# A change to a kernel

A Trainium2 kernel in raw Bass for eight cores. Each change is traced through the code before it is run; then its result is given, and at the end why.

## The inputs

The reference program's inputs, by name, type and shape, before any split over the cores:

~~~text
L0_attn_x: float32 [4, 2048, 2048]
L0_attn_Wq: float32 [2048, 1024]
L0_attn_Wk: float32 [2048, 1024]
L0_attn_Wkg1: float32 [2048, 16]
L0_attn_Wkg2: float32 [16, 1024]
L0_attn_bkg2: float32 [1024]
L0_attn_Wv: float32 [2048, 2048]
L0_attn_Wg: float32 [2048, 2048]
L0_attn_bg: float32 [2048]
L0_attn_Wo: float32 [2048, 2048]
L0_ffn_w_gate: float32 [8192, 2048]
L0_ffn_w_up: float32 [8192, 2048]
L0_ffn_w_down: float32 [2048, 8192]
~~~

## The kernel

This version passes the check below. Parts that the changes do not touch are left out, as marked.

~~~python
import contextlib
import numpy as np
import concourse.bass as bass
import concourse.mybir as mybir
from concourse.bass_utils import run_bass_kernel_spmd
F32 = mybir.dt.float32
BF16 = mybir.dt.bfloat16
# ... lines 8 to 13 stand in the diff
D = 2048
H = 8
DV = 256
CH = 128
TOK = 1024
NCH = TOK // CH
GA = 512
CPG = GA // CH
NG = TOK // GA
I8 = 8192
EPS = 1e-5
LN16 = float(np.log(16.0))
CW2 = float(1.0 / np.sqrt(2048.0))
CW8 = float(1.0 / np.sqrt(8192.0))
def hadamard(n):
    h = np.array([[1.0]], np.float32)
    while h.shape[0] < n:
        h = np.block([[h, h], [h, -h]])
    return np.ascontiguousarray(h, np.float32)
def tile_cols(w, m=128):
    di, no = w.shape
    t = w.reshape(di // 128, 128, no // m, m).transpose(2, 1, 0, 3)
    return np.ascontiguousarray(t.reshape(no // m * 128, di // 128 * m))
HS = 0.125
# ... lines 38 to 44 stand in the diff
    def __call__(self, instr, sem=None):
        sem = self.sem if sem is None else sem
        self.n[sem.name] = self.n.get(sem.name, 0) + 1
        self.last = (sem, self.n[sem.name])
        instr.then_inc(sem, 1)
        return self.last
    def wait(self):
        if self.last:
            self.h.wait_ge(*self.last)
    def need(self, tok):
        if tok and self.met.get(tok[0].name, 0) < tok[1]:
            self.met[tok[0].name] = tok[1]
            self.h.wait_ge(*tok)
def gate_up_order():
    alone, both = list(range(NS)), list(range(NS, 64))
    steps = [("g", oc, (0,)) for oc in alone] + [("g", oc, (0, 1)) for oc in both]
    for i, b in enumerate(both):
        steps.append(("u", b, (0, 1)))
        steps += [("u", a, (0,)) for a in alone if a * len(both) // NS == i]
    steps.append(("g", 0, (1,)))
    for oc in alone[1:]:
        steps += [("g", oc, (1,)), ("u", oc - 1, (1,))]
    return steps + [("u", NS - 1, (1,))]
STEPS_GU = gate_up_order()
NGU = len(STEPS_GU)
DN1, DNJ, LAST = NGU + 48, NGU + 96, NGU + 106
NSTEP = NGU + 112
def unit_table():
    table, k = [], 0
    for kind, oc, grps in STEPS_GU:
        table.append([(k + i, g) for i, g in enumerate(grps)])
        k += len(grps)
    return table, k
UNITS, NUNIT = unit_table()
LAST_UNIT = [max(k for us in UNITS for k, g in us if g == gg) for gg in range(2)]
# ... lines 80 to 86 stand in the diff
        self.job, self.of, self.stored, self.nstore, self.nload = None, None, False, 0, 0
class Early:
    def __init__(self, what):
        self.what, self.job, self.stored, self.nstore = what, None, True, 0
class Job:
    def __init__(self, n, what, entry, pos, eng, count, slot, prev):
        self.n, self.what, self.entry, self.pos = n, what, entry, pos
        self.eng, self.count, self.slot, self.prev, self.early = eng, count, slot, prev, None
        self.nth = prev.nth + 1 if prev else 1
        self.col = 64 * (what[0] == "u") + what[1]
def entry_table():
    ents, at_step, jobs, first = [], [], [], {}
    count, last, turn = {"a": 0, "v": 0, "t": 0}, {}, [0]
    sums = iter([(kind, i) for kind in "gud" for i in range(64)])
    sums_left = {"g": 64, "u": 64, "d": 64}
    JOB, COPY, EARLY = 3.35, 0.84, 16
    def add_job(what, entry, eng, slots):
# ... lines 104 to 106 left out
        jobs.append(Job(len(jobs), what, entry, entry.i if entry else len(ents) - 1, eng, count[eng],
                        slot, last.get(slot)))
        last[slot] = jobs[-1]
# ... lines 110 to 113 left out
    def add_early(what, slots):
        first[what] = Early(what)
        add_job(what, None, "t", slots)
        jobs[-1].early, first[what].job = first[what], jobs[-1]
    def add(what, step, slots):
        e = Entry(len(ents), what, step)
        ents.append(e)
        if what in first:
            e.of = first[what]
            e.of.stored = True
        else:
            first[what] = e
# ... lines 126 to 128 left out
    for eng in SUMS_ATT:
        add_sum(eng, (0, 1, 2))
    pe, dma, nd, sd = 0.0, 0.0, 0, None
    for s, (kind, oc, grps) in enumerate(STEPS_GU):
        slots = (0, 1, 2, 3, 4, 5) if 5 <= s < FIRST_C - 2 else (0, 1, 2)
        if FIRST_C - 2 <= s < FIRST_C + 24:
            slots = (0, 1, 2, 4, 5) if s < FIRST_C + 8 else (0, 1, 2, 5)
# ... lines 136 to 142 stand in the diff
            if sums_left["u"] and (dma + JOB <= pe or sums_left["u"] > FIRST_UP - 6 - s):
                add_sum("a", slots)
                dma += JOB
            elif sums_left["d"] and not sums_left["u"] and dma + JOB <= pe:
                add_sum("a", slots)
                dma += JOB
                sd = s
            elif nd < EARLY and sd and not sums_left["d"] and s > sd + 3 and dma + JOB + COPY <= pe:
                add_early(("d", 3 * nd), slots)
                nd += 1
                dma += JOB + COPY
# ... lines 154 to 156 left out
    for s in range(112):
        at_step.append(add(("d", s % 48 if s < 96 else s - 48), NGU + s, (0, 1, 2, 7)))
# ... lines 159 to 172 left out
SUMS, FJOBS = JOBS[:len(SUMS_ATT)], JOBS[len(SUMS_ATT):]
def sums_done(kind, eng):
    return max([j.count for j in JOBS if j.eng == eng != "t" and
                "gud".index(j.what[0]) <= "gud".index(kind)], default=0)
def upto(step):
    return ENT_AT[min(step + (3 if step >= 10 else 2), NSTEP - 1)].i + 1
# ... lines 179 to 183 left out
STEP_SUM = [None] + [1 + max(s for s in range(NGU) for j in jobs_of_step(s)
                             if j.eng != "t" and j.what[0] == kind) for kind in "ud"]
for m in (1, 2):
    assert min(s for s in range(NSTEP) for j in jobs_of_step(s)
               if j.what[0] == "gud"[m] and j.eng == "t") > STEP_SUM[m] + 1
class Transform:
    def __init__(self, n, nq, rot, t_had, vfree, afree, base, prep=None, lag=1):
        self.n, self.nq = n, nq
        self.t_stats, self.t_xh, self.t_tr = prep or ([], [], [])
        self.had = [t_had + q for q in range(nq)]
        self.out = [nq + q if q < rot else q - rot for q in range(nq)]
        free = [x for x in range(nq + 4) if x not in self.out]
        free = sorted(free, key=lambda x: (x < nq, x)) if rot < nq else free
        spare, self.M, self.A = free[0], free[1], free[2:4]
        idx, self.pairs = list(self.out), []
        def rec(lo, m):
            nonlocal spare
# ... lines 201 to 204 left out
            for i in range(m // 2):
                a, b = lo + i, lo + m // 2 + i
                sa, sb = idx[a], idx[b]
                self.pairs.append((sa, sb, spare, lo + m - 1, m == nq))
                idx[a], spare = spare, sa
        rec(0, nq)
        self.idx, self.spare = idx, spare
        self.finals = [x for p in self.pairs if p[4] for x in (p[2], p[1])]
        self.free = [spare, self.M] + self.A
        self.b_hb, self.b_fw, self.b_ab, self.b_mx, self.b_bc, self.b_q = base
        np_, na = len(self.pairs), nq
        self.t_pair, self.t_abs, self.t_max = [None] * np_, [None] * na, [None] * na
        t, ip, ia, im, vb, ab = t_had, 0, 0, 1, 0.0, 0.0
        while im < na:
            vb, ab = vfree(t) + min(vb, 0.0), afree(t) + min(ab, 0.0)
            while ip < np_ and vb > 0 and self.had[self.pairs[ip][3]] + lag <= t:
                self.t_pair[ip] = t
                ip, vb = ip + 1, vb - 2.6
            while im < na and vb > 0 and self.t_abs[im] is not None and self.t_abs[im] < t:
                self.t_max[im] = t
                im, vb = im + 1, vb - 1.3
            while ia < na and ab > 0:
# ... lines 227 to 229 left out
                if ia >= 2 and self.t_max[max(1, ia - 2)] is None:
                    break
                self.t_abs[ia] = t
                ia, ab = ia + 1, ab - 2.0
            t += 1
        self.t_fold = t
        self.t_col = t + 2
        self.t_bc = t + 3
        t = t + 3
        self.t_q, self.t_qc = [], []
        vb, ab = vfree(t), afree(t)
        while len(self.t_qc) < nq:
            while len(self.t_q) < nq and vb > 0 and (len(self.t_q) < 4 or
                                                     len(self.t_qc) > len(self.t_q) - 4):
                self.t_q.append(t)
                vb -= 2.4
            while len(self.t_qc) < len(self.t_q) and ab > 0 and self.t_q[len(self.t_qc)] <= t:
                self.t_qc.append(t)
                ab -= 2.0
# ... lines 249 to 264 stand in the diff
def wo_order(G, u):
    if G:
        return u % 4, u // 4
    return (u // 4, u % 4) if u < 8 else (2 + u % 2, (u - 8) // 2)
RU, B4, n_ru, n_b4 = {}, {}, 0, 0
for d in range(5):
# ... lines 271 to 285 left out
def build():
    nc = bass.Bass("TRN2", target_bir_lowering=False)
    din = lambda name, shape: nc.dram_tensor(name, shape, F32, kind="ExternalInput").ap()
    x_own = din("x_own", [TOK, D])
    x_pre = din("x_pre", [TOK, D])
    wq = din("wq", [1024, D])
    wk = din("wk", [2 * 128, 16 * 512])
    wkg2 = din("wkg2", [65, 1024])
    wv = din("wv", [4 * 128, 16 * 512])
    wg = din("wg", [1024, 4096])
    wo = din("wo", [4 * 128, 16 * 512])
    wgt = din("wgt", [I8, D])
# ... lines 298 to 319 stand in the diff
    rstdo = RA("rstdo", [128, 2 * NCH], F32)
    bst = RA("bst", [128, CPG, 24], F32)
    mv = RA("mv", [128, CPG, 2], F32)
    rstd = RA("rstd", [128, CPG], F32)
# ... lines 324 to 335 stand in the diff
        nc.const_aps.register(F32, float(np.float32(v)), cst_t[:, i:i + 1])
        nc.const_aps.register(F32, float(v), cst_t[:, i:i + 1])
    BASE = (nc.sbuf_base + 31) // 32 * 32
    KB = 1024
    O_X, O_R, O_P0, O_K, O_Q0, O_Q1 = 0, 32 * KB, 64 * KB, 96 * KB, 128 * KB, 144 * KB
    O_W, O_M = 160 * KB, 184 * KB
# ... lines 342 to 344 left out
    P2 = [AT("P2_0", [128, 64, 512], FP16, O_P0), AT("P2_1", [128, 64, 512], FP16, O_X)]
    x_res = AT("x_res", [128, NCH, D], BF16, O_X)
    xq = [AT(f"xq{g}", [128, 16, 512], BF16, (O_Q0, O_Q1)[g]) for g in range(2)]
    wfb = [AT(f"wfb{i}", [128, D], F32, off) for i, off in enumerate(
# ... lines 349 to 351 left out
    sig_scr = [AT(f"sig_scr{i}", [128, 512], FP16, O_M + (8 + i) * KB) for i in range(4)]
# ... lines 353 to 356 left out
    UL = AT("UL", [128, 256], FP16, O_P0)
# ... lines 358 to 363 left out
    gk = [AT(f"gk{i}", [128, 1024], FP16, O_M + (8 + 2 * i) * KB) for i in range(2)]
    dec = [AT(f"dec{i}", [128, 512], BF16, O_P0 + (1 + i) * KB) for i in range(6)]
    wk_f = [AT(f"wk_f{i}", [128, 4, 512], F32, off + 8 * KB * (i % 3))
            for i, off in enumerate([O_P0 + 8 * KB] * 3 + [O_W] * 3)]
# ... lines 368 to 377 left out
    o_h = AT("o_h", [128, H, NCH, DV], FP16, O_K)
    wq_s = [AT(f"wq_s{i}", [128, 16, 128], BF16, O_Q0 + 4 * KB * i) for i in range(4)]
    gkln = AT("gkln", [128, 1024], FP16, O_Q1)
# ... lines 381 to 383 left out
    rmask = AT("rmask", [128, NCH, CH], FP16, O_Q1 + 10 * KB)
    wv_s = [AT(f"wv_s{i}", [128, 16, 2 * DV], BF16, off)
            for i, off in enumerate((O_X, O_Q0 + 4 * KB, O_P0, O_X))]
# ... lines 387 to 394 left out
    a_t = [AT(f"a_t{c}", [128, D], FP16, O_M + 4 * KB * c) for c in range(CPG)]
    ps = [top.enter_context(nc.psum_tensor(f"ps{i}", [128, 512], F32)) for i in range(8)]
    psb = [t[:].bitcast(BF16) for t in ps]
    psh = [t[:].bitcast(FP16) for t in ps]
    quad = lambda t, q: t[:, 4 * q:4 * q + 4, :].rearrange("p j f -> p (j f)")
    xT_q = [quad(P2[1], 12 + q) for q in range(4)]
    xh = [quad(P2[1], 8 + q) for q in range(4)]
    SLOTS = [xT_q + xh, xT_q + xh] + [
        [quad(P2[g], q) for q in range(16)] + [quad(xq[g], q).bitcast(FP16) for q in range(4)]
        for g in range(2)]
    XQ_DST = [[quad(xq[g], q) for q in range(4)] for g in range(2)] + [
        [SLOTS[2 + g][XF[2 + g].idx[q]].bitcast(BF16) for q in range(16)] for g in range(2)]
    y_t = [[SLOTS[2 + g][XF[2 + g].free[c]] for c in range(CPG)] for g in range(2)]
    late = [SLOTS[2][XF[2].idx[q]] for q in range(16)]
# ... lines 409 to 443 left out
    s_wfl = [SEM(f"wf_loaded{i}") for i in range(8)]
    s_wsc, s_ter = SEM("weight_scaled"), SEM("weight_ternary")
    s_es = {i: SEM(f"early_stored{i}") for i in sorted({j.slot for j in JOBS if j.early})}
    s_st = [SEM(f"tern_stored{i}") for i in range(RING)]
    s_tl = [SEM(f"tern_loaded{i}") for i in range(RING)]
    s_gu, s_gue, s_sig, s_sg = SEM("gu_mm"), SEM("gu_evacuated"), SEM("g_sigmoid"), SEM("g_silu")
# ... lines 450 to 455 stand in the diff
    s_q8, s_xq = SEM("q_int8"), SEM("q_bf16")
    s_fv, s_fr, s_fo = SEM("final_var"), SEM("final_rstd"), SEM("final_sum")
    s_yst = [SEM(f"y_stored{i}") for i in range(2)]
    def used(step):
        if step < NGU:
            return s_gu, UNITS[step][-1][0] + 1
        d = step - NGU
# ... lines 463 to 488 left out
    def copy_of(what):
        kind, i = what
        if kind == "d":
            return tern_d[i * 128:(i + 1) * 128, :]
        r = 2 * i + "gu".index(kind)
        return tern_gu[r * 128:(r + 1) * 128, :]
    def int8_tile(x, i):
        buf = SLOTS[x.n][x.A[i % 4 // 2]].bitcast(I8T)
# ... lines 497 to 510 left out
    def tensor_program(t):
# ... lines 512 to 597 left out
        for q in range(32):
# ... lines 599 to 603 left out
            elif q == 1:
# ... lines 605 to 647 left out
        def bank_free(r):
            if r >= 3:
                t.wait_ge(s_re, r - 2)
            elif r == 0:
# ... lines 652 to 671 left out
        def gates(e, n):
            r, h, oc, half = RU[("g", e, n)], 2 * e + n // 4, n // 2 % 2, n % 2
# ... lines 674 to 676 left out
            for j in range(16):
                mm = t.matmul(out=ps[r % 3][:, 0:512],
                              lhsT=wg_s[h % 2][:, j, oc * 128:(oc + 1) * 128],
# ... lines 680 to 700 left out
        def o_transposes(h, vh):
# ... lines 702 to 704 left out
            for c in range(NCH):
                mm = t.transpose(out=psh[4 + (h >= 6 and vh)][:, c * 128:(c + 1) * 128],
                                 in_=o_h[:, h, c, vh * 128:(vh + 1) * 128], identity=idh_t)
# ... lines 708 to 778 left out
        def weight_sums(n):
            t.wait_ge(s_sr, n + 1)
            t.wait_ge(s_oe, 4 * NCH) if n == 0 else t.wait_ge(s_bcc, 4 if n == 1 or DOWN_FIRST else 5)
            t.matmul(out=ps[7][:, 0:1], lhsT=ones_t, rhs=sred[:, 0:1], start=True,
# ... lines 783 to 785 left out
        def prep_transposes(x, c):
# ... lines 787 to 791 left out
            for half in range(2):
                u = x.n * 24 + 2 * c + half
                if u >= 3:
                    t.wait_ge(s_hbe, u - 2)
                for i in range(8):
                    j = half * 8 + i
                    mm = t.transpose(out=bank16[u % 3][:, i * 128:(i + 1) * 128],
                                     in_=xh[c][:, j * 128:(j + 1) * 128], identity=idh_t)
                mm.then_inc(s_hb, 1)
# ... lines 801 to 810 stand in the diff
                for j in range(4):
                    neg = bin(j & jo).count("1") % 2
                    mm = t.matmul(out=ps[4 + u % 3][:, 0:512],
# ... lines 814 to 819 stand in the diff
                t.wait_ge(s_bcc, x.b_bc)
            t.wait_ge(s_sc2, (1, 1, 3 if DOWN_FIRST else 2, 3)[x.n])
            for c in range(CPG):
                mm = t.transpose(out=max16[:, c * 128:(c + 1) * 128],
                                 in_=SLOTS[x.n][x.M][:, c * 128:(c + 1) * 128], identity=idh_t)
            mm.then_inc(s_mtp, 1)
        def broadcast(x, i):
            diag = SLOTS[x.n][x.M if i else x.spare].bitcast(F32)[:, 512:1024]
            t.wait_ge(s_dg, x.b_bc + i + 1)
            if i:
                t.wait_ge(s_bcc, x.b_bc + i)
# ... lines 831 to 842 stand in the diff
                    broadcast(x, 0)
                if step == x.t_bc + 1 and x.n < 2:
                    broadcast(x, 1)
        def wait_tile(e):
            if e.job is not None:
                t.wait_ge(s_ter, e.job.count)
            else:
                t.wait_ge(s_tl[e.slot], 16 * e.nload)
        def gate_up(step):
            e = ENT_AT[step]
            wait_tile(e)
            for k, g in UNITS[step]:
                t.wait_ge(s_gue, k - 3) if k >= 4 else t.wait_ge(s_we, 29 + k)
# ... lines 856 to 861 left out
        def down_part(step, g, tok, bank):
            k4 = (step - NGU) % 16
            w = tq[ENT_AT[step].slot][:].rearrange("p j c -> p (j c)")
            for kk in range(4):
                mm = t.matmul(out=ps[bank][:, 0:512],
                              lhsT=XQ_DST[2 + g][k4][:, kk * 512 + tok * 128:
                                                     kk * 512 + tok * 128 + 128],
# ... lines 869 to 871 left out
        def down(step):
            b, k4 = (step - NGU) // 16, (step - NGU) % 16
# ... lines 874 to 876 left out
            for g in range(2) if b == 6 else (b // 3,):
                for tok in range(CPG):
                    if k4 == 0 and b == 0:
                        t.wait_ge(s_gue, NUNIT - 3 + tok)
                    elif k4 == 0 and b != 3:
                        t.wait_ge(s_dev, 4 * (0, 0, 1, 2, 2, 3, 4 + g)[b] + tok + 1)
                    mm = down_part(step, g, tok, tok + 4 * (b in (3, 5) or g and b == 6))
# ... lines 884 to 887 left out
        def down_last():
            for g in range(2):
                for tok in range(CPG):
                    for step in range(LAST, NSTEP):
                        if g == 0 and tok == 0:
                            wait_tile(ENT_AT[step])
                        mm = down_part(step, g, tok, 4 * g + tok)
                    mm.then_inc(s_dnb, 1)
        for step in range(WO0 + 4, 0):
# ... lines 897 to 900 left out
        for step in range(LAST):
            beside(step)
            for n in (1, 2):
                if step == STEP_SUM[n] + 1:
                    weight_sums(n)
            gate_up(step) if step < NGU else down(step)
        down_last()
    def vector_program(v):
        own = Own(v, own_v)
        for tile in (t1p[0], t1p[1], t1o):
            v.memset(tile[:], 1.0)
        for i, val in enumerate(CVALS):
# ... lines 913 to 944 left out
        def weight_abs(n):
            for _, j in zip(range(n), sums):
                job_loaded(v, j)
                own(v.tensor_reduce(out=scol[:, j.col:j.col + 1], in_=wfb[j.slot][:], axis=AX.X,
# ... lines 949 to 1026 left out
        def gates(e, n):
            r, h, oc, half = RU[("g", e, n)], 2 * e + n // 4, n // 2 % 2, n % 2
# ... lines 1029 to 1058 left out
        def state(e, c):
            v.wait_ge(s_kv, 7 * e + c + 1)
            for hh in range(2):
                own.need(tok_S.get((e % 2, hh)))
                T, kv, col = T_s[e % 2][:, hh, :], ps[5][:, hh * DV:(hh + 1) * DV], 8 * (2 * e + hh) + c - 1
                if c == 0:
                    i = v.tensor_tensor(out=T, in0=kv, in1=T, op=OP.add)
                else:
                    i = v.scalar_tensor_tensor(out=T, in0=T, scalar=dl[:, col:col + 1], in1=kv,
# ... lines 1068 to 1136 left out
        def x1_sum(G, ci):
            a = a_t[ci % 2 if G else ci]
            v.wait_ge(s_ar, 4 * G + ci + 1)
            tok = own(v.tensor_scalar(out=a[:], in0=a[:], scalar1=mvw[:, ci, 0:1],
                                      scalar2=rstdw[:, ci:ci + 1], op0=OP.subtract, op1=OP.mult))
            v.wait_ge(s_xl[G], 16)
            own.need(tok)
            own(v.tensor_tensor(out=x_res[:, 4 * G + ci, :], in0=x_res[:, 4 * G + ci, :], in1=a[:],
                                op=OP.add), s_x1)
        def weight_sums(n):
# ... lines 1147 to 1151 left out
            own(v.tensor_reduce(out=sred[:, 0:1], in_=scol[:, lo:lo + 64], axis=AX.X, op=OP.add), s_sr)
        def weight_scales(n):
            col = slice(n, n + 1)
            v.wait_ge(s_sm, n + 1)
            own(v.tensor_scalar(out=s_col[:, col], in0=ps[7][:, 0:1], scalar1=1.0 / (D * I8),
                                scalar2=EPS, op0=OP.mult, op1=OP.max))
            own.wait()
            own(v.tensor_scalar(out=s127[:, col], in0=s_col[:, col], scalar1=1.0 / 127.0,
                                scalar2=None, op0=OP.mult, op1=OP.bypass))
            own(v.reciprocal(out=is_col[:, col], in_=s_col[:, col]), s_sc2)
        weight_sums(0)
        bank7, max16 = ps[7], psh[7]
        written = [{} for _ in XF]
        scaled = [None] * len(XF)
# ... lines 1166 to 1191 left out
        def butterfly(x, p):
            sa, sb, sp, quads, final = x.pairs[p]
            S, w = SLOTS[x.n], written[x.n]
            v.wait_ge(s_hbe, x.b_hb + 4 * (quads + 1))
            for slot in (sa, sb, sp):
                own.need(w.get(slot))
            w[sp] = own(v.tensor_tensor(out=S[sp], in0=S[sa], in1=S[sb], op=OP.add),
                        s_fw if final else None)
            own.need(w[sp])
            w[sb] = own(v.tensor_tensor(out=S[sb], in0=S[sa], in1=S[sb], op=OP.subtract),
                        s_fw if final else None)
            w[sa] = w[sb]
        def max_take(x, j):
            S, w = SLOTS[x.n], written[x.n]
            v.wait_ge(s_ab, x.b_ab + j + 1)
# ... lines 1207 to 1212 stand in the diff
            own(v.tensor_tensor(out=m[:, 0:1024], in0=m[:, 0:1024], in1=m[:, 1024:2048], op=OP.max))
            own.wait()
            own(v.tensor_tensor(out=m[:, 0:512], in0=m[:, 0:512], in1=m[:, 512:1024], op=OP.max),
                s_mr)
        def diag(x, i, col):
            d = SLOTS[x.n][x.M if i else x.spare].bitcast(F32)[:, 512:1024]
            own.wait()
            for c in range(CPG):
                own(v.tensor_scalar(out=d[:, c * 128:(c + 1) * 128], in0=idf_t,
                                    scalar1=col[:, c:c + 1], scalar2=None, op0=OP.mult,
                                    op1=OP.bypass), s_dg if c == CPG - 1 else None)
        def columns(x):
            g = x.n % 2
            v.wait_ge(s_mtp, x.n + 1)
            own(v.tensor_reduce(out=amx[:], in_=max16[:, 0:512].rearrange("p (c f) -> p c f", c=CPG),
                                axis=AX.X, op=OP.max))
            own.wait()
            if x.n < 2:
                own(v.tensor_scalar(out=am1[g][:], in0=amx[:], scalar1=CW2 / HS, scalar2=EPS,
                                    op0=OP.mult, op1=OP.max))
                own.wait()
                own(v.reciprocal(out=kcol[:], in_=am1[g][:]))
                own.wait()
                own(v.tensor_scalar(out=kcol[:], in0=kcol[:], scalar1=127.0 * CW2 / HS, scalar2=None,
                                    op0=OP.mult, op1=OP.bypass))
                diag(x, 0, kcol)
                own(v.tensor_scalar(out=gcol[:], in0=am1[g][:], scalar1=s127[:, 0:1], scalar2=None,
                                    op0=OP.mult, op1=OP.bypass))
                diag(x, 1, gcol)
            else:
                own(v.tensor_tensor(out=amx[:], in0=amx[:], in1=am1[g][:], op=OP.mult))
                own.wait()
                own(v.tensor_scalar(out=gcol[:], in0=amx[:], scalar1=CW8 / HS, scalar2=EPS,
                                    op0=OP.mult, op1=OP.max))
                own.wait()
                own(v.reciprocal(out=kcol[:], in_=gcol[:]))
                own.wait()
                own(v.tensor_tensor(out=kcol[:], in0=kcol[:], in1=am1[g][:], op=OP.mult))
                own.wait()
                own(v.tensor_scalar(out=kcol[:], in0=kcol[:], scalar1=127.0 * CW8 / HS, scalar2=None,
                                    op0=OP.mult, op1=OP.bypass))
                diag(x, 0, kcol)
                own(v.tensor_scalar(out=deq8[g][:], in0=gcol[:], scalar1=s127[:, 2:3], scalar2=None,
                                    op0=OP.mult, op1=OP.bypass))
        def bcast_copy(x, i):
            v.wait_ge(s_bc, x.b_bc + i + 1)
            dst = bc_g[x.n][:] if i else SLOTS[x.n][x.spare].bitcast(F32)[:, 0:512]
            tok = own(v.tensor_copy(out=dst, in_=bank7[:, 0:512]), s_bcc)
            if i == 0:
                scaled[x.n] = tok
        def quantise(x, i):
            own.need(scaled[x.n])
            if i >= 4:
                v.wait_ge(s_xq, x.b_q + i - 3)
            S = SLOTS[x.n]
            k = S[x.spare].bitcast(F32)[:, 0:512]
            v.tensor_tensor(out=int8_tile(x, i).rearrange("p (j f) -> p j f", j=4),
                            in0=S[x.idx[i]].rearrange("p (j f) -> p j f", j=4),
# ... lines 1271 to 1281 left out
        def final_sum(g, c):
            v.wait_ge(s_fr, 4 * g + c + 1)
            tok = own(v.tensor_scalar(out=y_t[g][c], in0=y_t[g][c], scalar1=mvy[g][:, c, 0:1],
# ... lines 1285 to 1288 left out
            own.need(tok)
# ... lines 1290 to 1292 left out
        def beside(step):
            for x in XF:
                for c, at in enumerate(x.t_stats):
                    if at == step:
# ... lines 1297 to 1300 left out
                for c, at in enumerate(x.t_xh):
                    if at == step:
                        xhat(x, c)
                for p in range(len(x.pairs)):
                    if x.t_pair[p] == step:
                        butterfly(x, p)
                if step == x.t_fold:
                    fold(x)
                if step == x.t_col:
                    columns(x)
                if step == x.t_bc:
                    bcast_copy(x, 0)
                if step == x.t_bc + 1 and x.n < 2:
                    bcast_copy(x, 1)
                for i in range(x.nq):
                    if x.t_q[i] == step:
                        quantise(x, i)
        def maxima(step):
# ... lines 1319 to 1325 stand in the diff
                n, P, tok = pending.pop(0)
                v.wait_ge(s_sig, n + 1)
                own.need(tok)
                silu_at[0] = own(v.tensor_tensor(out=P, in0=P, in1=sig_scr[n % 4][:], op=OP.mult), s_sg)
        silu_at, n_gate = [None], [0]
        def gate_up(step):
            kind, oc, _ = STEPS_GU[step]
            if step == FIRST_C:
                v.wait_ge(s_x1s, 16 * NCH)
            if step >= FIRST_C and kind == "g" and oc % 8 == 0:
                wait_job(v, [j for j in JOBS if j.slot == 3 + oc // 8][-1])
            if step in (FIRST_UP, NGU - 1):
                silu(0)
            for k, g in UNITS[step]:
                P = P2[g][:, oc, :]
                v.wait_ge(s_gu, k + 1)
                if kind == "g":
                    tok = own(v.tensor_tensor(out=P, in0=ps[k % 4][:, 0:512], in1=bc_g[g][:],
                                              op=OP.mult), s_gue)
                    pending.append((n_gate[0], P, tok))
                    n_gate[0] += 1
                    silu(1)
                else:
                    own.need(silu_at[0])
                    own(v.scalar_tensor_tensor(out=P, in0=ps[k % 4][:, 0:512], scalar=s127[:, 1:2],
                                               in1=P, op0=OP.mult, op1=OP.mult), s_gue)
        for step in range(WO0, 0):
# ... lines 1353 to 1360 left out
        for step in range(NSTEP):
            beside(step)
            for n in (1, 2):
                if step == STEP_SUM[n]:
                    weight_sums(n)
                if step == STEP_SUM[n] + 1:
                    weight_scales(n)
            if step < NGU:
                gate_up(step)
            maxima(step)
            for j in jobs_of_step(step):
                if j.entry:
                    clamp(j.entry)
                elif j.early:
                    clamp_early(j.early)
            if step < NGU:
                continue
            d = step - NGU - 17
            if d >= 0 and d % 16 == 0:
                final_stats(d // 48, d // 16 % 3, range(CPG))
        for g in range(NG):
# ... lines 1382 to 1384 left out
    def scalar_program(s):
        own = Own(s, own_a)
# ... lines 1387 to 1405 left out
        def x_transposed(n):
            c = x_chunk(n)
            for half in range(2):
# ... lines 1409 to 1411 left out
                s.activation(out=xT[:, half * 8:half * 8 + 8, c * 128:(c + 1) * 128],
                             in_=psb[4 + half].rearrange("p (j f) -> p j f", j=8),
                             func=AF.Copy).then_inc(s_xte, 1)
# ... lines 1415 to 1423 left out
        def decay(n, half):
# ... lines 1425 to 1428 left out
            elif half == 0 and n >= 2:
# ... lines 1430 to 1432 left out
        own(s.activation(out=rstdx[:, 0:1], in_=cst_t[:, 1:2], func=AF.Ln, bias=EPS))
        own.wait()
        def cast(out, in_):
            return s.activation(out=out, in_=in_, func=AF.Copy)
# ... lines 1437 to 1447 left out
        for n in range(8):
# ... lines 1449 to 1463 left out
            elif n >= 3:
                sum_some(1)
        for q in range(32):
# ... lines 1467 to 1470 left out
            s.activation(out=Z[:, 4 * half:4 * half + 4, j, :],
                         in_=ps[q % 4][:, 0:512].rearrange("p (h f) -> p h f", h=4),
                         func=AF.Copy).then_inc(s_ze, 1)
# ... lines 1474 to 1500 left out
        for m in range(16):
            h, half = m // 2, m % 2
            s.wait_ge(s_km, m + 1)
            s.activation(out=kq[:, h, 4 * half:4 * half + 4, 0, :],
                         in_=ps[m % 4][:, 0:512].rearrange("p (c f) -> p c f", c=4),
                         func=AF.Copy).then_inc(s_ke, 1)
# ... lines 1507 to 1509 left out
            elif m >= 3 and m not in (6, 10):
# ... lines 1511 to 1517 left out
        def o_copy(e, c):
            n = 8 * e + c
            s.wait_ge(s_om, n + 1)
            s.activation(out=o_h[:, 2 * e:2 * e + 2, c, :],
                         in_=ps[6 + n % 2][:, 0:512].rearrange("p (h f) -> p h f", h=2),
                         func=AF.Copy).then_inc(s_oe, 1)
        def gate_sig(e, n):
            r, h, oc, half = RU[("g", e, n)], 2 * e + n // 4, n // 2 % 2, n % 2
# ... lines 1526 to 1528 left out
            s.activation(out=P_T[half][:, pj(half, 2 * h + oc), :], in_=ps[r % 3][:, 0:512],
                         func=AF.Sigmoid, bias=bg_c[:, 2 * h + oc:2 * h + oc + 1]
# ... lines 1531 to 1549 left out
        def wo_copy(G, u):
# ... lines 1551 to 1554 left out
            s.activation(out=a_t[ci % 2 if G else ci][:, cb * 512:(cb + 1) * 512],
                         in_=ps[u % 4][:, 0:512], func=AF.Copy).then_inc(s_we, 1)
# ... lines 1557 to 1565 left out
        def scale(j):
# ... lines 1567 to 1570 left out
            s.activation(out=w.bitcast(I8T)[:, 0:D], in_=w, func=AF.Copy,
                         scale=is_col[:, m:m + 1]).then_inc(s_wsc, 1)
# ... lines 1573 to 1578 left out
        def evacuate(g, tok, cb, bank):
            s.activation(out=y_t[g][tok][:, cb * 512:(cb + 1) * 512], in_=ps[bank][:, 0:512],
                         func=AF.Copy, scale=deq8[g][:, tok:tok + 1]).then_inc(s_dev, 1)
# ... lines 1582 to 1593 left out
        def transposed(x, c):
            for half in range(2):
                u = x.n * 24 + 2 * c + half
                s.wait_ge(s_hb, u + 1)
                s.activation(out=P2[1][:, 48 + half * 8:56 + half * 8, c * 128:(c + 1) * 128],
                             in_=bank16[u % 3].rearrange("p (j f) -> p j f", j=8),
                             func=AF.Copy).then_inc(s_hbe, 1)
        def hadamard_out(x, q):
            for jo in range(4):
                u = x.b_hb + 4 * q + jo
# ... lines 1604 to 1609 stand in the diff
                s.wait_ge(s_mx, x.b_mx + max(1, j - 2))
            s.activation(out=SLOTS[x.n][x.A[j % 2]], in_=SLOTS[x.n][x.finals[j]],
                         func=AF.Abs).then_inc(s_ab, 1)
        def widen(x, i):
# ... lines 1614 to 1619 stand in the diff
                        prep_rstd(x, c)
# ... lines 1621 to 1628 stand in the diff
                    if x.t_abs[j] == step:
                        absolute(x, j)
                for i in range(x.nq):
                    if x.t_qc[i] == step:
                        widen(x, i)
        for step in range(WO0, 0):
            if step == -7:
                for j in jobs_of_step(-1):
                    scale(j)
            beside_first(step)
# ... lines 1639 to 1645 stand in the diff
        for step in range(NSTEP):
            beside_first(step)
            for j in jobs_of_step(step):
                if j.entry:
                    scale(j)
                elif j.eng == "a":
                    weight_abs(j)
            if step < NGU:
                if STEPS_GU[step][0] == "g":
                    for k, g in UNITS[step]:
                        s.wait_ge(s_gue, k + 1)
                        if n_gate >= 4:
                            s.wait_ge(s_sg, n_gate - 3)
                        s.activation(out=sig_scr[n_gate % 4][:], in_=P2[g][:, STEPS_GU[step][1], :],
                                     func=AF.Sigmoid).then_inc(s_sig, 1)
                        n_gate += 1
            elif (step - NGU) % 16 == 15 and step < DNJ:
                b = (step - NGU) // 16
                for tok in range(CPG):
                    s.wait_ge(s_dnb, b * 4 + tok + 1)
                    evacuate(b // 3, tok, b % 3, tok + 4 * (b in (3, 5)))
# ... lines 1667 to 1672 left out
        for g in range(NG):
            for tok in range(CPG):
                s.wait_ge(s_dnb, 24 + 4 * g + tok + 1)
                evacuate(g, tok, 3, 4 * g + tok)
                final_rstd(g, tok)
    def gpsimd_program(p):
# ... lines 1679 to 1688 left out
        p.dma_start(out=hi_t[:], in_=c_hf).then_inc(s_hi, 16)
# ... lines 1690 to 1745 left out
        for j in FJOBS:
# ... lines 1747 to 1751 left out
            elif j.early:
# ... lines 1753 to 1755 left out
    def sync_program(y):
# ... lines 1757 to 1765 left out
        def load_job(j):
            if j.prev:
                wait_job(y, j.prev)
            elif j.slot < 3:
# ... lines 1770 to 1773 left out
            if j.slot not in seen and j.slot == 7:
                y.wait_ge(s_gue, NUNIT)
                y.wait_ge(s_sg, 2 * 64)
            seen.add(j.slot)
            kind, i = j.what
            y.dma_start(out=wfb[j.slot][:], in_=src[kind][i * 128:(i + 1) * 128, :]
# ... lines 1780 to 1813 left out
        while njob < len(SUMS):
            load_job(JOBS[njob])
            njob += 1
        while njob < len(JOBS):
# ... lines 1818 to 1851 left out
def stage_shared(inp):
    f = lambda a: np.ascontiguousarray(np.asarray(a, dtype=np.float32))
    jj, ii = np.meshgrid(np.arange(128), np.arange(128), indexing="ij")
    eye = np.eye(128, dtype=np.float32)
    had = hadamard(128) * np.float32(HS)
    after = (jj > ii).astype(np.float32)
    bias = f(inp["L0_attn_bkg2"]).reshape(1, 1024)
    wkg2 = np.zeros((65, 1024), np.float32)
    wkg2[0:16] = f(inp["L0_attn_Wkg2"])
    wkg2[32] = bias
    wkg2[64] = bias
    return dict(
        wq=tile_cols(f(inp["L0_attn_Wq"])),
        wk=tile_cols(f(inp["L0_attn_Wk"]), 512),
        wkg2=wkg2,
        wv=tile_cols(f(inp["L0_attn_Wv"]), 512),
        wg=tile_cols(f(inp["L0_attn_Wg"]), 256),
        wo=tile_cols(f(inp["L0_attn_Wo"]), 512),
# ... lines 1870 to 1881 stand in the diff
def kernel(L0_attn_x, L0_attn_Wq, L0_attn_Wk, L0_attn_Wkg1, L0_attn_Wkg2, L0_attn_bkg2,
           L0_attn_Wv, L0_attn_Wg, L0_attn_bg, L0_attn_Wo,
           L0_ffn_w_gate, L0_ffn_w_up, L0_ffn_w_down):
    x = np.ascontiguousarray(np.asarray(L0_attn_x, dtype=np.float32))
    shared = stage_shared(dict(
        L0_attn_Wq=L0_attn_Wq, L0_attn_Wk=L0_attn_Wk, L0_attn_Wkg1=L0_attn_Wkg1,
# ... lines 1888 to 1890 left out
        L0_ffn_w_down=L0_ffn_w_down))
    zeros_pre = np.zeros((TOK, D), np.float32)
# ... lines 1893 to 1896 left out
    for c in range(8):
        seq, half = c // 2, c % 2
        m = dict(shared)
        m["x_own"] = np.ascontiguousarray(x[seq, half * TOK:(half + 1) * TOK, :])
        m["x_pre"] = np.ascontiguousarray(x[seq, 0:TOK, :]) if half == 1 else zeros_pre
        in_maps.append(m)
    res = run_bass_kernel_spmd(nc, in_maps, core_ids=list(range(8)))
    out = np.empty((4, 2048, D), np.float32)
# ... lines 1905 to 1908 left out
~~~

## The check

Each version is built for the chip and then run in the instruction-level simulator with its race detector on. The run must end, and the outputs must be finite and agree with the reference within bounds. A version can fail by a data race, a semaphore race, a deadlock, NaN or inf, wrong values, a read of memory that it has not written, or a refusal by the build. The simulator fills memory that was never written with NaN and refuses most reads of bytes that still belong to an earlier tile.

## Change 1, to the kernel above

~~~diff
--- before.py
+++ after.py
@@ -8,6 +8,7 @@
 FP16 = mybir.dt.float16
 FP8 = mybir.dt.float8e4
 I8T = mybir.dt.int8
+U16 = mybir.dt.uint16
 AF = mybir.ActivationFunctionType
 OP = mybir.AluOpType
 AX = mybir.AxisListType
@@ -38,7 +39,7 @@
 WO0, WO1 = -32, -16
 NS = 24
 RING = 6
-SUMS_ATT = "av" * 5 + "v" * 14 + "a" * (10 + 8 + 40 + 10)
+SUMS_ATT = "av" * 5 + "v" * 14 + "a" * (10 + 8 + 40 + 20)
 class Own:
     def __init__(self, h, sem):
         self.h, self.sem, self.n, self.last, self.met = h, sem, {}, None, {}
@@ -80,7 +81,8 @@
 FIRST_UP = min(s for s in range(NGU) if STEPS_GU[s][0] == "u")
 FIRST_1 = min(s for s in range(NGU) if 1 in STEPS_GU[s][2])
 FIRST_C = max(s for s in range(NGU) if 0 in STEPS_GU[s][2]) + 1
-T8, T9 = FIRST_C + 1, NGU + 2
+LAG = 2
+LAST_1 = [FIRST_C - 1 + LAG, NGU - 1 + LAG]
 class Entry:
     def __init__(self, i, what, step):
         self.i, self.slot, self.what, self.step = i, i % RING, what, step
@@ -136,7 +138,9 @@
         new = (kind, oc) not in first
         at_step.append(add((kind, oc), s, slots))
         dma = max(dma, pe - 8.0) + (JOB + COPY * (oc < NS) if new else COPY)
-        pe = max(pe, dma - 8.0) + 3.45 * len(grps) + (3.6 if T8 <= s < T8 + 16 else 0.0)
+        pe = max(pe, dma - 8.0) + 3.45 * len(grps) + (
+            0.9 if LAST_1[0] + 4 <= s < LAST_1[0] + 20 else 0.0)
+        dma += 0.42 * len(grps) * (kind == "u") + 27.0 * (s == LAST_1[0] + 2)
         assert NS % 8 == 0
         n = 0
         while n < len(grps) and s >= NS + 2:
@@ -249,16 +253,61 @@
             t += 1
             vb, ab = vfree(t), afree(t)
         self.t_end = t
+class Long:
+    def __init__(self, n, last, vfree, afree, base):
+        nq = 16
+        self.n, self.nq, self.idx = n, nq, list(range(nq))
+        self.t_stats, self.t_xh, self.t_tr, self.pairs = [], [], [], []
+        self.spare, self.M, self.A = nq, nq + 1, [nq + 2, nq + 3]
+        self.free = [self.spare, self.M] + self.A
+        self.b_bc, self.b_q = base
+        self.t_load = [last + 2 + q // 4 for q in range(nq // 2)]
+        self.had = [last + 4 + q for q in range(nq)]
+        self.t_abs = [None] * nq
+        self.t_max = [None] + [self.had[j] + 1 for j in range(1, nq)]
+        self.t_fold = max(self.t_max[-1], STEP_SUM[2]) + 1
+        self.t_col, self.t_bc = self.t_fold + 2, self.t_fold + 3
+        t = self.t_bc
+        self.t_q, self.t_qc = [], []
+        vb, ab = vfree(t), afree(t)
+        while len(self.t_qc) < nq:
+            while len(self.t_q) < nq and vb > 0 and (len(self.t_q) < 4 or
+                                                     len(self.t_qc) > len(self.t_q) - 4):
+                self.t_q.append(t)
+                vb -= 2.4
+            while len(self.t_qc) < len(self.t_q) and ab > 0 and self.t_q[len(self.t_qc)] <= t:
+                self.t_qc.append(t)
+                ab -= 2.0
+            t += 1
+            vb, ab = vfree(t), afree(t)
+        self.t_end = t
 XF = [
     Transform(0, 4, 4, -13, lambda t: 9.0, lambda t: 9.0, (8, 0, 0, 0, 0, 0),
               ([-22 + 2 * c for c in range(4)], [-21 + 2 * c for c in range(4)],
                [-20 + 2 * c for c in range(4)]), 0),
     Transform(1, 4, 4, 5, lambda t: 2.0, lambda t: 1.7, (32, 4, 4, 3, 2, 4),
               ([-12, -8, -4, 0], [-1, -1, 1, 2], [1, 2, 3, 4])),
-    Transform(2, 16, 2, T8, lambda t: 5.8 if t < T8 + 16 else 2.7, lambda t: 2.3,
-              (48, 8, 8, 6, 4, 8)),
-    Transform(3, 16, 2, T9, lambda t: 5.8 if t < T9 + 16 else 3.1, lambda t: 2.3,
-              (112, 24, 24, 21, 5, 24))]
+    Long(2, LAST_1[0], lambda t: 2.7, lambda t: 2.3, (4, 8)),
+    Long(3, LAST_1[1], lambda t: 3.1, lambda t: 2.3, (5, 24))]
+def pass_table():
+    first, saves, unit, done = {}, {}, {}, {}
+    for s, (kind, oc, grps) in enumerate(STEPS_GU):
+        for g in grps if kind == "u" else ():
+            first.setdefault(s + LAG, []).append((g, oc))
+            done[g, oc // 4] = s + LAG + 1
+    for (g, q), s in sorted(done.items(), key=lambda x: (x[1], x[0])):
+        saves.setdefault(s, []).append((g, q))
+    u = 48
+    for s in range(NSTEP):
+        for g, oc in first.get(s, ()):
+            unit["first", g, oc] = u
+            u += 1
+        for x in XF[2:]:
+            if s in x.had:
+                unit["second", x.n - 2, s - x.had[0]] = u
+                u += 4
+    return first, saves, unit
+FIRST_AT, SAVE_AT, HB = pass_table()
 assert XF[0].t_end <= 0 and XF[1].t_end < FIRST_1 and STEP_SUM[1] > XF[1].t_bc + 2
 DOWN_FIRST = STEP_SUM[2] + 2 < XF[2].t_col
 assert DOWN_FIRST or XF[2].t_bc + 2 < STEP_SUM[2] and STEP_SUM[2] + 2 < NGU
@@ -298,22 +347,21 @@
     wut = din("wut", [I8, D])
     wdt = din("wdt", [I8, D])
     c_k = din("c_k", [128, 768])
-    c_hf = din("c_hf", [128, 384])
+    c_hf = din("c_hf", [128, 512])
     c_f = din("c_f", [128, 272])
     y_out = nc.dram_tensor("y", [TOK, D], F32, kind="ExternalOutput").ap()
     tern_gu = nc.dram_tensor("tern_gu", [2 * NS * 128, D], FP8, kind="Internal").ap()
     tern_d = nc.dram_tensor("tern_d", [64 * 128, D], FP8, kind="Internal").ap()
+    hid_d = [nc.dram_tensor(f"hid{g}", [I8, GA], FP16, kind="Internal").ap() for g in range(NG)]
     x1_d = nc.dram_tensor("x1_d", [TOK, D], BF16, kind="Internal").ap()
     top = contextlib.ExitStack()
     RA = lambda name, shape, dt: top.enter_context(nc.sbuf_tensor(name, shape, dt))
     SEM = lambda name: top.enter_context(nc.semaphore(name))
-    hi_t = RA("hi_t", [128, 384], FP16)
+    hi_t = RA("hi_t", [128, 512], FP16)
     cf_t = RA("cf_t", [128, 272], F32)
     cst_t = RA("cst_t", [128, 8], F32)
-    s_col = RA("s_col", [128, 4], F32)
-    is_col = RA("is_col", [128, 4], F32)
-    s127 = RA("s127", [128, 4], F32)
-    sred = RA("sred", [128, 4], F32)
+    small = RA("small", [128, 32], F32)
+    s_col, is_col, s127, sred = [small[:, 4 * i:4 * i + 4] for i in range(4)]
     scol = RA("scol", [128, 128], F32)
     mvx = RA("mvx", [128, 2, 2], F32)
     rstdx = RA("rstdx", [128, 2], F32)
@@ -324,12 +372,10 @@
     bstw = RA("bstw", [128, CPG, 24], F32)
     mvw = RA("mvw", [128, CPG, 2], F32)
     rstdw = RA("rstdw", [128, CPG], F32)
-    amx = RA("amx", [128, CPG], F32)
+    amx, kcol, gcol = [small[:, 16 + 4 * i:20 + 4 * i] for i in range(3)]
     am1 = [RA(f"am1_{g}", [128, CPG], F32) for g in range(2)]
-    kcol = RA("kcol", [128, CPG], F32)
-    gcol = RA("gcol", [128, CPG], F32)
     deq8 = [RA(f"deq8_{g}", [128, CPG], F32) for g in range(2)]
-    hpm_t, idh_t = hi_t[:, 0:256], hi_t[:, 256:384]
+    hpm_t, idh_t, hk_t = hi_t[:, 0:256], hi_t[:, 256:384], hi_t[:, 384:512]
     idf_t, ones_t, bg_c = cf_t[:, 0:128], cf_t[:, 128:256], cf_t[:, 256:272]
     CVALS = [EPS, 1.0, -LN16]
     for i, v in enumerate(CVALS):
@@ -450,6 +496,8 @@
     s_dn, s_dnb, s_dev = SEM("dn_tile_used"), SEM("dn_bank_done"), SEM("dn_evacuated")
     s_pv, s_pr, s_xh = SEM("prep_var"), SEM("prep_rstd"), SEM("xhat_ready")
     s_hb, s_hbe = SEM("had_bank_done"), SEM("had_bank_evacuated")
+    s_hst = [SEM(f"hidden_stored{g}") for g in range(NG)]
+    s_hld = [SEM(f"hidden_loaded{q}") for q in range(8)]
     s_fw, s_ab, s_mx = SEM("butterfly_final"), SEM("abs_done"), SEM("max_taken")
     s_mr, s_mtp = SEM("max_ready"), SEM("max_transposed")
     s_dg, s_bc, s_bcc = SEM("diag_ready"), SEM("bcast_mm"), SEM("bcast_copied")
@@ -801,10 +849,7 @@
         def hadamard_quad(x, q):
             src = SLOTS[x.n][q]
             if q == 0:
-                if x.n < 2:
-                    t.wait_ge(s_hbe, x.b_hb)
-                else:
-                    t.wait_ge(s_gue, LAST_UNIT[x.n - 2] + 1)
+                t.wait_ge(s_hbe, x.b_hb)
             for jo in range(4):
                 u = x.b_hb + 4 * q + jo
                 t.wait_ge(s_hbe, u - 2)
@@ -814,6 +859,19 @@
                                   lhsT=hpm_t[:, neg * 128:(neg + 1) * 128],
                                   rhs=src[:, j * 512:(j + 1) * 512], start=(j == 0), stop=(j == 3))
                 mm.then_inc(s_hb, 1)
+        def first_pass(g, oc, k):
+            u = HB["first", g, oc]
+            t.wait_ge(s_gue, k + 1)
+            t.wait_ge(s_hbe, u - 2)
+            t.matmul(out=ps[4 + u % 3][:, 0:512], lhsT=hpm_t[:, 0:128], rhs=P2[g][:, oc, :],
+                     start=True, stop=True).then_inc(s_hb, 1)
+        def second_pass(g, q):
+            t.wait_ge(s_hld[q // 2], 16 * (g + 1))
+            for i in range(4):
+                u = HB["second", g, q] + i
+                t.wait_ge(s_hbe, u - 2)
+                t.matmul(out=ps[4 + u % 3][:, 0:512], lhsT=hk_t, rhs=P2[g][:, 4 * q + i, :],
+                         start=True, stop=True).then_inc(s_hb, 1)
         def max_transposes(x):
             t.wait_ge(s_mr, x.n + 1)
             if x.b_bc:
@@ -831,12 +889,16 @@
             t.matmul(out=bank7[:, 0:512], lhsT=ones_t, rhs=diag, start=True,
                      stop=True).then_inc(s_bc, 1)
         def beside(step):
+            for g, oc in FIRST_AT.get(step, ()):
+                first_pass(g, oc, [k for k, gg in UNITS[step - LAG] if gg == g][0])
             for x in XF:
                 for c, at in enumerate(x.t_tr):
                     if at == step:
                         prep_transposes(x, c)
-                if step in x.had:
+                if step in x.had and x.n < 2:
                     hadamard_quad(x, step - x.had[0])
+                elif step in x.had:
+                    second_pass(x.n - 2, step - x.had[0])
                 if step == x.t_col:
                     max_transposes(x)
                 if step == x.t_bc:
@@ -1207,6 +1269,20 @@
             own.need(w.get(x.M))
             w[x.M] = own(v.tensor_tensor(out=S[x.M], in0=S[x.A[0]] if j == 1 else S[x.M],
                                          in1=S[x.A[j % 2]], op=OP.max), s_mx)
+        def magnitude(x, j):
+            S, w = SLOTS[x.n], written[x.n]
+            v.wait_ge(s_hbe, HB["second", x.n - 2, j] + 4)
+            own.need(w.get(x.M))
+            for i in ((0, 1) if j == 1 else (j,)):
+                A = x.A[i % 2]
+                own.need(w.get(A))
+                w[A] = own(v.tensor_scalar(out=S[A].bitcast(U16), in0=S[i].bitcast(U16),
+                                           scalar1=0x7fff, scalar2=None, op0=OP.bitwise_and,
+                                           op1=OP.bypass))
+            own.need(w[A])
+            tok = own(v.tensor_tensor(out=S[x.M], in0=S[x.A[0]] if j == 1 else S[x.M],
+                                      in1=S[x.A[j % 2]], op=OP.max))
+            w[x.M], w[x.A[0]], w[x.A[1]] = tok, tok, tok
         def fold(x):
             m = SLOTS[x.n][x.M]
             own.wait()
@@ -1319,7 +1395,7 @@
             for x in XF:
                 for j in range(1, x.nq):
                     if x.t_max[j] == step:
-                        max_take(x, j)
+                        (max_take if x.n < 2 else magnitude)(x, j)
         pending = []
         def silu(keep):
             while len(pending) > keep:
@@ -1604,6 +1680,26 @@
                 s.wait_ge(s_hb, u + 1)
                 s.activation(out=SLOTS[x.n][x.out[q]][:, jo * 512:(jo + 1) * 512],
                              in_=ps[4 + u % 3][:, 0:512], func=AF.Copy).then_inc(s_hbe, 1)
+        def first_out(g, oc):
+            u = HB["first", g, oc]
+            s.wait_ge(s_hb, u + 1)
+            s.activation(out=P2[g][:, oc, :], in_=ps[4 + u % 3][:, 0:512],
+                         func=AF.Copy).then_inc(s_hbe, 1)
+        def second_out(g, q):
+            for i in range(4):
+                u = HB["second", g, q] + i
+                s.wait_ge(s_hb, u + 1)
+                s.activation(out=P2[g][:, 4 * q + i, :], in_=ps[4 + u % 3][:, 0:512],
+                             func=AF.Copy).then_inc(s_hbe, 1)
+        def save_hidden(g, q):
+            s.wait_ge(s_hbe, max(HB["first", g, 4 * q + i] for i in range(4)) + 1)
+            s.dma_start(out=hid_d[g][q * 512:(q + 1) * 512, :].rearrange("(j p) f -> p j f", p=128),
+                        in_=P2[g][:, 4 * q:4 * q + 4, :]).then_inc(s_hst[g], 16)
+        def load_hidden(g, q):
+            s.wait_ge(s_hst[g], 16 * 16)
+            s.dma_start(out=P2[g][:, 8 * q:8 * q + 8, :],
+                        in_=hid_d[g].rearrange("(p t) f -> p t f", t=64)[:, 8 * q:8 * q + 8, :]
+                        ).then_inc(s_hld[q], 16)
         def absolute(x, j):
             s.wait_ge(s_fw, x.b_fw + j + 1)
             if j >= 2:
@@ -1614,6 +1710,8 @@
             s.wait_ge(s_q8, x.b_q + i + 1)
             s.activation(out=XQ_DST[x.n][i], in_=int8_tile(x, i), func=AF.Copy).then_inc(s_xq, 1)
         def beside_first(step):
+            for g, oc in FIRST_AT.get(step, ()):
+                first_out(g, oc)
             for x in XF:
                 for c, at in enumerate(x.t_stats):
                     if at + 1 == step:
@@ -1621,8 +1719,16 @@
                 for c, at in enumerate(x.t_tr):
                     if at == step:
                         transposed(x, c)
-                if step in x.had:
+                if step in x.had and x.n < 2:
                     hadamard_out(x, step - x.had[0])
+                elif step in x.had:
+                    second_out(x.n - 2, step - x.had[0])
+            for g, q in SAVE_AT.get(step, ()):
+                save_hidden(g, q)
+            for x in XF[2:]:
+                for q, at in enumerate(x.t_load):
+                    if at == step:
+                        load_hidden(x.n - 2, q)
         def beside_last(step):
             for x in XF:
                 for j in range(x.nq):
@@ -1639,7 +1745,7 @@
             if step == -12:
                 sum_some(1)
             wo_copy(int(step >= WO1), step - (WO1 if step >= WO1 else WO0))
-            if step < -13 and step % 2:
+            if step < -13:
                 sum_some(1)
             beside_last(step)
         n_gate = 0
@@ -1870,12 +1976,12 @@
         wgt=tile_cols(f(inp["L0_ffn_w_gate"]).T),
         wut=tile_cols(f(inp["L0_ffn_w_up"]).T),
         wdt=np.ascontiguousarray(
-            f(inp["L0_ffn_w_down"]).T.reshape(16, 4, 128, 4, 512).transpose(3, 0, 2, 1, 4)
+            f(inp["L0_ffn_w_down"]).T.reshape(128, 16, 4, 4, 512).transpose(3, 1, 0, 2, 4)
             .reshape(8192, 2048)),
         c_k=np.concatenate([
             eye, (jj <= ii).astype(np.float32), after, 1 - after,
             f(inp["L0_attn_Wkg1"]).reshape(16, 128, 16).transpose(1, 0, 2).reshape(128, 256)], axis=1),
-        c_hf=np.concatenate([had, -had, eye], axis=1),
+        c_hf=np.concatenate([had, -had, eye, np.kron(hadamard(64), np.eye(2, dtype=np.float32))], axis=1),
         c_f=np.concatenate([eye, np.ones((128, 128), np.float32),
                             f(inp["L0_attn_bg"]).reshape(16, 128).T], axis=1),
     )
~~~

### Trace

1. Hunks in order.
- `U16`; ten more "a" sums (102 of 192 sums in attention); `T8, T9` replaced by `LAG`, `LAST_1`.
- `entry_table`: cost model of `pe` and `dma`.
- `Long` replaces `Transform` for groups 0 and 1; `pass_table` gives `FIRST_AT`, `SAVE_AT`, `HB`.
- DRAM `hid_d`; `hi_t` to 512 columns; seven small tensors become slices of `small`; ten semaphores `s_hst`, `s_hld`.
- Tensor: `first_pass`, `second_pass` on banks 4 to 6. Vector: `magnitude`. Scalar: evacuations, stores, loads, and one sum per step below -13.
- Host: `wdt` layout and a Kronecker matrix in `c_hf`.

2. Steps in numbers. NS=24 gives 64 gate steps, then 40+24 up steps, so FIRST_C=128; 48 more give NGU=176. `LAST_1` is [129, 177]. Group 0: last first pass 129, saves by 130, loads 131 and 132, second passes 133 to 148. Group 1: 177, 178, 179 and 180, 181 to 196.

3. Does the new transform equal the old? The first pass uses `hpm_t[:, 0:128]`, HS times H128, on each tile `oc`. The store puts channel 128·oc+pp in that DRAM row. The load view `"(p t) f -> p t f", t=64` gives p=2·oc+pp//64, t=pp%64. `np.kron(hadamard(64), eye(2))` is symmetric, mixes oc and keeps the low bit of p. The result is HS·(H64⊗H128), the old scale. Output channel is 64p+t.

4. Does the down weight follow? `reshape(128,16,4,4,512)` reads row 64p+4·k4+kk, and `transpose(3,1,0,2,4)` gives (b,k4,p,kk,c). `down_part` takes quad k4, tile kk of `XQ_DST[2+g]`; `idx` is the identity, so t=4·k4+kk. They match.

5. Semaphore `s_hbe` numbering. The earlier transforms end at 32+16=48, and `u = 48` starts there. Each step numbers first passes, then second passes; tensor `beside` and scalar `beside_first` run them in that order. Unit 48 uses bank 4 and waits 46, which means unit 45, the last in bank 4, is out. A middle quad takes four counts, waits `u - 2` each. `magnitude` waits `HB[...] + 4`, all four tiles. The total is 48+128+128=304 with matching increments on both sides.

6. Can banks 4 to 6 clash? Gate/up uses `ps[k % 4]`; sums, maxima and broadcast use bank 7. Down uses banks 4 to 7 from b=3, step 224. Group 1's second passes finish at 196. The earlier Hadamard on the same banks ends at step 8, and the first first-pass is at 66. No clash.

7. Reads before `first_pass`. It waits `s_gue` for k+1, with k the up unit of step-2, so the product is in P2. The scalar overwrites the tile in place only after `s_hb`. Group 1's tiles 0 to 23 also hold job buffers 3 to 5, but the unchanged `wait_job` before oc 0, 8, 16 guards those, and first passes follow the ups.

8. DRAM round trip. `save_hidden` waits on the maximum unit count, so the ACT writes have completed. Could a load overwrite a quad still being stored, or read DRAM early? `s.wait_ge(s_hst[g], 16 * 16)` needs all sixteen stores in full. The Trainium skill's DMA page warns that with several DMAs in flight on one semaphore a partial count does not show that any one of them has landed; here the wait is for the total. Each `s_hld[q]` has one load per group, and group 1's load comes after group 0's second pass through `s_hb`, `s_hbe` and `s_hst`, so 16 and 32 are not ambiguous. Removing `s_gue` from `hadamard_quad` leaves nothing uncovered.

9. Deadlock through the blocking waits? At step s the tensor engine needs evacuations by the scalar engine at s. The scalar's tail at s-1 needs only `s_gue` of s-1, earlier in tensor order. Vector `t_max` is `had + 1`. The wait on `s_hst` depends only on stores already issued. For group 1, scalar step 191 waits for `s_dnb` of the first down block, and tensor finishes that after its own second pass at 191, whose evacuations precede the wait. No cycle in the printed lines. The ten extra early sums pair with steps -32 to -14: 19 instead of 9, exactly +10. Part of sync's order is left out.

10. `magnitude`. j=1 masks quads 0 and 1 into A0, A1, then M is their max; j=2 masks into A0 after `own.need(w.get(A))`, whose token is the max that read it. j=15 masks into A1. `0x7fff` clears the fp16 sign. Vector raw-bit mode is exact on uint16 and passes immediates as bits; how the builder encodes the integer is not printed.

11. Slots 16 to 19 are now spare, M and A, all in `xq[g]`. Is `xq[0]` still read? The last group-0 matmul is at step 127; `magnitude` follows `s_hbe`, after `s_gue` of those units. For group 1 the write is at 183, after 175. `y_t` reuses them: the last `widen` waits `s_q8`, so quantise has read `spare`, and the evacuation is later on ACT.

12. `t_fold` takes `max(..., STEP_SUM[2]) + 1`, so `DOWN_FIRST` holds always, and `weight_scales(2)` at STEP_SUM[2]+1 precedes `t_col`. The `s_sc2` wait of 3 and `b_bc` of 4 and 5 agree. Can all down sums fit before the assertion on STEP_SUM? About 90 remain; a rough run of the slack gives slightly more, since the 27.0 bump raises `pe` through `dma - 8.0`. The exact step cannot be formed with lines left out.

13. `Long` has every field the printed users take; `butterfly`, `absolute` and `max_take` are never called with it. `hi_t` grows 256 bytes, the seven 16-byte tensors merge into 128; the total is not available. `c_hf` matches `hi_t` at 512 columns.

14. Weighing: no printed line breaks an order, a count or the arithmetic. The riskiest new access is the in-place reload of P2, closed by the full-count wait on `s_hst[g]`. Residual doubts are the job schedule's assertions, sync's order and the integer immediate. The forecast is that it passes.

Verdict before the run: it passes the check (chance of passing: 75 in 100).

### Result

The version passed the check. It also gave the right result on a Trainium2 chip.

## Why change 1 passed

A near version read memory that it had not written, or went out of bounds:

~~~text
RuntimeError: Attempt to read data for sbuf tensor small (id: 9) accessed memory that's uninitialized
~~~

From that version to this one:

~~~diff
--- before.py
+++ after.py
@@ -266,5 +266,5 @@
         self.t_abs = [None] * nq
         self.t_max = [None] + [self.had[j] + 1 for j in range(1, nq)]
-        self.t_fold = self.t_max[-1] + 1
+        self.t_fold = max(self.t_max[-1], STEP_SUM[2]) + 1
         self.t_col, self.t_bc = self.t_fold + 2, self.t_fold + 3
         t = self.t_bc
~~~

The rule comes from the code and the message: bytes of `small` must be written before they are read. For group 0, `columns` reads `s127[:, 2:3]`, a slice of `small`, to form `deq8[g]`. The writer is `weight_scales(2)`, which the vector engine runs at `STEP_SUM[2] + 1`; `columns` runs at `t_col`.

`self.t_fold = max(self.t_max[-1], STEP_SUM[2]) + 1` with `self.t_col, self.t_bc = self.t_fold + 2, self.t_fold + 3` puts `t_col` at `STEP_SUM[2] + 3` or later, so the write comes two steps before the read at least.

The near version tied the fold only to its own maxima. For group 0 `had[15]` is 148, `t_max[-1]` 149, `t_fold` 150 and `t_col` 152. It got past `assert DOWN_FIRST or XF[2].t_bc + 2 < STEP_SUM[2]`; with `t_bc` 153 that allows `STEP_SUM[2]` below 150, where the scale comes first, or above 155, where it comes after `columns`. The first is excluded: with `STEP_SUM[2]` at most 149 the new `max` is still 149, and for group 1 `t_max[-1]` is 197, above any `STEP_SUM[2]`, so the edit would change nothing. `STEP_SUM[2]` was therefore above 155, and `columns` at step 152 read the scale before `weight_scales(2)` wrote it. The message names the tensor, not the column; it fits `s127[:, 2:3]`, since `amx`, `kcol` and `gcol` are written inside `columns` before their reads. The near version on a chip: not run.

The trace in hindsight. The forecast was right. Step 12 decided it: "`weight_scales(2)` at STEP_SUM[2]+1 precedes `t_col`" is the order that the near version lost. It did not name the read of `s127[:, 2:3]`, and step 14 ranked the P2 reload as riskiest instead.

One statement is false. Step 9: "needs only `s_gue` of s-1"; the scalar's tail also waits `s.wait_ge(s_sg, n_gate - 3)`, and `widen` waits `s_q8`.

Step 12's "a rough run of the slack gives slightly more" was a guess over left-out lines, and its reason is wrong: the 27.0 is added to `dma`, and `pe` follows only to `dma - 8.0`, so the test `dma + JOB <= pe` for a further sum gets harder, not easier. The result settles the doubts of step 14: the schedule's assertions hold, sync's order does not hang, and the `0x7fff` immediate works, on the chip too.

To carry over. When a change moves a consumer to an earlier step of a static schedule, list every value it reads, per-weight scales included, and compare each writer's step with the reader's. An assertion that permits both orders of two events does not show that a read in one of them is safe.
